# A change to a kernel

A Trainium2 kernel in raw Bass. Each change is traced through the code before it is run; then its result is given, and at the end why.

## The kernel

This version passes the check below. Parts that the changes do not touch are left out, as marked.

~~~python
from contextlib import ExitStack
import concourse.bass as bass
from concourse import mybir
P = 128
BANK = 512
F32, F16, BF16, I32 = mybir.dt.float32, mybir.dt.float16, mybir.dt.bfloat16, mybir.dt.int32
ALU = mybir.AluOpType
ACT = mybir.ActivationFunctionType
AX = mybir.AxisListType
EPS = 1e-5
HEADS, GROUPS = 32, 8
QGROUP = 64
# ... lines 13 to 20 left out
def build_constants(nc, ident, identb, causal, ones, sem):
    zeroed, made = sem("consts_zeroed"), sem("consts_made")
    with nc.Block() as block:
        @block.gpsimd
        def _(pool):
# ... lines 26 to 35 left out
class RowNorm:
    def __init__(self, nc, ctx, sem, name, in_scale, out_scale):
        self.nc = nc
        self.keep, self.root_scale = in_scale ** -2, (in_scale / out_scale) ** 2
        sb = lambda n, s: ctx.enter_context(nc.sbuf_tensor(f"{name}_{n}", s, F32))
# ... lines 41 to 45 left out
    def on_vector(self, dve, r, wait_source, source, target, done):
        nc = self.nc
        for s in range(2):
            wait_source(s)
            rows = source(s)
            half = rows.shape[-1] // 2
            nc.vector.bn_stats(self.stats[:, s, 0, :], rows[:, 0:half])
            nc.vector.bn_stats(self.stats[:, s, 1, :], rows[:, half:]).then_inc(self.stats_done, 1)
        dve.wait_ge(self.stats_done, 2 * r + 2)
        dve.sem_inc(self.stats_seen, 1)
# ... lines 56 to 61 left out
        nc.vector.reciprocal(self.rstd[:], self.root[:]).then_inc(self.rstd_done, 1)
        dve.wait_ge(self.rstd_done, r + 1)
        for s in range(2):
            nc.vector.tensor_scalar(target(s), source(s), self.mv[:, s, 0:1], self.rstd[:, s:s + 1],
                                    ALU.subtract, ALU.mult).then_inc(done, 1)
# ... lines 67 to 70 left out
def project_qk(nc, x, wq, wkv, ident, x_hi, x_lo, w_hi, w_lo, wv_hi, wv_lo, qk_hi, qk_lo, sem):
    T, D = x.shape
    KC = D // P
    QK = qk_hi.shape[0]
    NB, TILES, COLS = T // BANK, BANK // P, QK // P
    VC = wv_hi.shape[2]
    RING = 5
# ... lines 78 to 86 left out
    hi_stored = [sem(f"b_hi_stored{b}") for b in range(RING)]
    lo_stored = [sem(f"b_lo_stored{b}") for b in range(RING)]
    out_scale = QS / (XS * WS)
    with ExitStack() as ctx:
        sb = lambda n, s, d=F32: ctx.enter_context(nc.sbuf_tensor("b_" + n, s, d))
        X, XN = sb("x", [P, TILES, D]), sb("xn", [P, TILES, D])
        W = sb("w", [P, WBUF, D + 2 * VC])
        HI, LO = sb("hi", [P, RING, BANK], F16), sb("lo", [P, RING, BANK], F16)
# ... lines 95 to 114 left out
        def _(sp):
            def load_tile(b, s):
                sp.dma_start(X[:, s, :], x[bass.ds((TILES * b + s) * P, P), :]).then_inc(x_loaded[s], 16)
            def body(b, first, last):
                if not last:
                    for s in range(TILES):
                        sp.wait_ge(norm_done, TILES * b + s + 1)
                        load_tile(b + 1, s)
                for c in range(COLS):
                    r = c % RING
                    sp.wait_ge(hi_done, COLS * b + c + 1)
                    sp.dma_start(qk_hi[c * P:(c + 1) * P, bass.ds(b * BANK, BANK)], HI[:, r, :]
                                 ).then_inc(hi_stored[r], 16)
                    sp.wait_ge(lo_done, COLS * b + c + 1)
                    sp.dma_start(qk_lo[c * P:(c + 1) * P, bass.ds(b * BANK, BANK)], LO[:, r, :]
                                 ).then_inc(lo_stored[r], 16)
            for s in range(TILES):
                load_tile(0, s)
            for i in range(KC):
                if i >= WBUF:
                    sp.wait_ge(w_cut_lo, 3 * (i - WBUF) + 3)
                sp.dma_start(W[:, i % WBUF, 0:D], wq[i * P:(i + 1) * P, :]).then_inc(w_loaded[i % WBUF], 16)
                sp.dma_start(W[:, i % WBUF, D:], wkv[i * P:(i + 1) * P, :]).then_inc(w_loaded[i % WBUF], 16)
# ... lines 138 to 142 left out
        def _(pe):
            def turn(b, s):
                pe.wait_ge(norm_done, TILES * b + s + 1)
                if isinstance(b, int) and b == 0:
# ... lines 147 to 150 left out
                for c in range(KC):
                    last = nc.tensor.transpose(turned_rows(b, s)[:, c * P:(c + 1) * P], XN[:, s, c * P:(c + 1) * P], ident[:])
                last.then_inc(turned, 1)
            def column_chunk(b, c, k):
                wh, wl = (w[:, k, c * P:(c + 1) * P] for w in (w_hi, w_lo))
                xh, xl = (x[:, k, bass.ds(b * BANK, BANK)] for x in (x_hi, x_lo))
                o = PS[:, c % RING, :]
# ... lines 158 to 160 left out
            def body(b, first, last):
                pe.wait_ge(x_cut_lo, TILES * b + TILES)
                if first:
                    for k in range(KC):
                        pe.wait_ge(w_cut_lo, 3 * k + 3)
                        for c in range(RING):
                            done = column_chunk(b, c, k)
                            if k == KC - 1:
                                done.then_inc(product, 1)
                for c in range(COLS):
                    if not (first and c < RING):
                        pe.wait_ge(lo_done, COLS * b + c + 1 - RING)
                        for k in range(KC):
                            done = column_chunk(b, c, k)
                        done.then_inc(product, 1)
                    if c in TURN_AFTER and not last:
                        turn(b + 1, TURN_AFTER[c])
            for s in range(TILES):
                turn(0, s)
            all_blocks(pe, body)
        @block.scalar
        def _(act):
# ... lines 183 to 186 left out
            def body(b, first, last):
                for c in range(COLS):
                    if not (first and c < RING):
                        act.wait_ge(hi_stored[c % RING], 16 * (2 * b + c // RING))
                    act.wait_ge(product, COLS * b + c + 1)
                    nc.scalar.activation(HI[:, c % RING, :], PS[:, c % RING, :], ACT.Copy, scale=out_scale
                                         ).then_inc(hi_done, 1)
                    if not last:
                        if c in NORM_AFTER:
                            norm.on_scalar(act, 2 * (b + 1) + NORM_AFTER[c])
                        if c in TURN_AFTER:
                            cut_tile(b + 1, TURN_AFTER[c])
# ... lines 199 to 202 left out
            for i in range(KC):
                act.wait_ge(w_loaded[i % WBUF], 32 * (i // WBUF) + 32)
                nc.scalar.activation(w_hi[:, i, 0:D], W[:, i % WBUF, 0:D], ACT.Copy, scale=WS).then_inc(w_cut_hi, 1)
                for kind in range(2):
                    nc.scalar.activation(columns(w_hi, wv_hi, i, kind), of_kind(W[:, i % WBUF, D:], kind),
                                         ACT.Copy, scale=WS).then_inc(w_cut_hi, 1)
            all_blocks(act, body)
        @block.vector
        def _(dve):
            def normalise_pair(b, pair):
                at = 2 * pair
                norm.on_vector(dve, 2 * b + pair, lambda s: dve.wait_ge(x_loaded[at + s], 16 * b + 16),
                               lambda s: X[:, at + s, :], lambda s: XN[:, at + s, :], norm_done)
# ... lines 216 to 219 left out
            def body(b, first, last):
                for c in range(COLS):
                    if not (first and c < RING):
                        dve.wait_ge(lo_stored[c % RING], 16 * (2 * b + c // RING))
                    dve.wait_ge(hi_done, COLS * b + c + 1)
                    nc.vector.scalar_tensor_tensor(LO[:, c % RING, :], PS[:, c % RING, :], out_scale,
                                                   HI[:, c % RING, :], ALU.mult, ALU.subtract).then_inc(lo_done, 1)
                    if not last:
                        if c in NORM_AFTER:
                            normalise_pair(b + 1, NORM_AFTER[c])
                        if c in TURN_AFTER:
                            cut_tile(b + 1, TURN_AFTER[c])
            for pair in range(2):
                normalise_pair(0, pair)
            for s in range(TILES):
                cut_tile(0, s)
            for i in range(KC):
                dve.wait_ge(w_cut_hi, 3 * i + 3)
                nc.vector.scalar_tensor_tensor(w_lo[:, i, 0:D], W[:, i % WBUF, 0:D], WS, w_hi[:, i, 0:D],
                                               ALU.mult, ALU.subtract).then_inc(w_cut_lo, 1)
                for kind in range(2):
                    nc.vector.scalar_tensor_tensor(
                        columns(w_lo, wv_lo, i, kind), of_kind(W[:, i % WBUF, D:], kind), WS, columns(w_hi, wv_hi, i, kind),
                        ALU.mult, ALU.subtract).then_inc(w_cut_lo, 1)
            all_blocks(dve, body)
def attend(nc, x_hi, x_lo, wv_hi, wv_lo, qk_hi, qk_lo, v_sb, ident, identb, causal, ones, c_hi, c_lo, sem):
    T = qk_hi.shape[1]
    D = c_hi.shape[1] * P
    HD = D // HEADS
    NT, NB, REP = T // P, T // BANK, HEADS // GROUPS
# ... lines 250 to 319 stand in the diff
        C, R, CN = sb("c", [P, 2, BANK]), sb("r", [P, BANK]), sb("cn", [P, 2, BANK])
        ST, RT = sb("st", [P, BANK]), sb("rt", [P, BANK // HD])
        S1 = ps("s1", [P, REP, BANK])
# ... lines 323 to 432 stand in the diff
                if half == 0 and i >= 2:
                    pe.wait_ge(v_done, i - 1)
                KC = x_hi.shape[1]
                for k in range(half * KC // 2, (half + 1) * KC // 2):
                    xh, xl = (x[:, k, i * P:(i + 1) * P] for x in (x_hi, x_lo))
                    o = S2[:, i % 2, 0:VC]
                    nc.tensor.matmul(o, xh, wv_hi[:, k, :], start=(k == 0), stop=False)
                    nc.tensor.matmul(o, xh, wv_lo[:, k, :], start=False, stop=False)
# ... lines 441 to 620 stand in the diff
    D = KC * P
    PAIRS = T // P // 2
    wo_loaded, bo_loaded = [sem(f"d_wo_loaded{k}") for k in range(KC)], sem("d_bo_loaded")
    wo_cut_hi, wo_cut_lo = sem("d_wo_cut_hi"), sem("d_wo_cut_lo")
    x_loaded, x1_stored = [sem(f"d_x_loaded{s}") for s in range(2)], [sem(f"d_x1_stored{s}") for s in range(2)]
    y_product, y_read, y_normed, x1_done = sem("d_y_product"), sem("d_y_read"), sem("d_y_normed"), sem("d_x1_done")
    norm_done, turned, hi_done, lo_done = sem("d_norm_done"), sem("d_turned"), sem("d_hi_done"), sem("d_lo_done")
    with ExitStack() as ctx:
        sb = lambda n, s, d=F32: ctx.enter_context(nc.sbuf_tensor("d_" + n, s, d))
        WO, BO = sb("wo", [P, 2, D]), sb("bo", [P, D])
        wo_hi, wo_lo = sb("wo_hi", [P, KC, D], F16), sb("wo_lo", [P, KC, D], F16)
        X, Y, X1, XN = (sb(n, [P, 2, D]) for n in ("x", "y", "x1", "xn"))
        y_norm = RowNorm(nc, ctx, sem, "d_y_norm", 1.0, 1.0)
        x_norm = RowNorm(nc, ctx, sem, "d_x_norm", 1.0, XS)
        YP = ctx.enter_context(nc.psum_tensor("d_yp", [P, 2, D], F32))
        XT = ctx.enter_context(nc.psum_tensor("d_xt", [P, 2, D], F32))
        raw = [t[:, s, :] for t in (WO, XN, X1, Y) for s in range(2)]
        assert len(raw) == KC
        block = ctx.enter_context(nc.Block())
        def tokens(i, s):
            return bass.ds((2 * i + s) * P, P)
        @block.sync
        def _(sp):
            def load_rows(i):
                for s in range(2):
                    sp.dma_start(X[:, s, :], x[tokens(i, s), :]).then_inc(x_loaded[s], 16)
# ... lines 647 to 652 left out
            sp.dma_start(BO[:], bo.rearrange("(o n) -> o n", o=1).broadcast_to([P, D])).then_inc(bo_loaded, 16)
            load_rows(0)
            with sp.Fori(0, PAIRS - 1) as i:
# ... lines 656 to 661 left out
        def _(pe):
            def product_chunk(i, s, k):
                ch, cl = (c[:, k, tokens(i, s)] for c in (c_hi, c_lo))
                for stat, w, a, z in ((ch, wo_hi, 1, 0), (ch, wo_lo, 0, 0), (cl, wo_hi, 0, 1)):
                    for n in range(0, D, BANK):
# ... lines 667 to 674 left out
            def turn(i):
                for s in range(2):
                    pe.wait_ge(norm_done, 2 * i + s + 1)
                    for c in range(KC):
                        last = nc.tensor.transpose(XT[:, s, c * P:(c + 1) * P], XN[:, s, c * P:(c + 1) * P],
                                                   ident[:])
# ... lines 681 to 689 left out
            with pe.Fori(2, PAIRS) as i:
# ... lines 691 to 696 left out
        def _(dve):
            def read_product(i, s):
                dve.wait_ge(y_product, 2 * i + s + 1)
                nc.vector.scalar_tensor_tensor(Y[:, s, :], YP[:, s, :], 1.0 / (CS * WS), BO[:],
                                               ALU.mult, ALU.add).then_inc(y_read, 1)
# ... lines 702 to 706 left out
            def body(i, first=False, last=False):
                read_product(i, 1)
                y_norm.on_vector(dve, i, lambda s: dve.wait_ge(y_read, 2 * i + s + 1),
                                 lambda s: Y[:, s, :], lambda s: Y[:, s, :], y_normed)
                if not first:
                    cut_turned(i - 1)
                if not last:
                    dve.wait_ge(x1_done, 2 * i + 1)
                    read_product(i + 1, 0)
                x_norm.on_vector(dve, i, lambda s: dve.wait_ge(x1_done, 2 * i + s + 1),
                                 lambda s: X1[:, s, :], lambda s: XN[:, s, :], norm_done)
            for k in range(KC):
                dve.wait_ge(wo_cut_hi, k + 1)
                nc.vector.scalar_tensor_tensor(wo_lo[:, k, :], raw[k], WS, wo_hi[:, k, :],
                                               ALU.mult, ALU.subtract).then_inc(wo_cut_lo, 1)
            dve.wait_ge(bo_loaded, 16)
            read_product(0, 0)
            body(0, first=True)
# ... lines 725 to 729 left out
        def _(act):
# ... lines 731 to 746 left out
        def _(pool):
            def residual(i, first):
                for s in range(2):
# ... lines 750 to 753 left out
                    nc.gpsimd.tensor_tensor(X1[:, s, :], X[:, s, :], Y[:, s, :], ALU.add).then_inc(x1_done, 1)
# ... lines 755 to 757 left out
def gate_and_up(nc, x2_hi, x2_lo, quantised, ident, wd_hi, wd_lo, h_hi, h_lo, sem):
    KC, T = x2_hi.shape[1], x2_hi.shape[2]
    D = KC * P
    NB = T // BANK
# ... lines 762 to 764 left out
    CHUNKS = FULL + (REST > 0)
# ... lines 766 to 775 left out
    hi_stored, lo_stored = ([sem(f"e_{n}_stored{s}") for s in range(2)] for n in ("hi", "lo"))
    FREE = 2
    with ExitStack() as ctx:
        sb = lambda n, s, d=F32: ctx.enter_context(nc.sbuf_tensor("e_" + n, s, d))
# ... lines 780 to 790 left out
        def number(chunk):
# ... lines 792 to 795 left out
        def after(chunk):
            j, parity = chunk
            return (j, 1) if parity == 0 else (j + 1, 0)
        def weights(chunk, kind):
            j, parity = chunk
            return 6 * j + 3 * parity + kind, (parity + kind) % 2
        def wait_positive(eng, signal, value):
            if not (isinstance(value, int) and value <= 0):
                eng.wait_ge(signal, value)
# ... lines 805 to 807 left out
        def table(t, kind, chunk):
# ... lines 809 to 811 left out
            at = bass.ds(number(chunk) * (P // QGROUP), n // QGROUP)
            return t[kind][:, :, at].unsqueeze(3).broadcast_to([P, KC, n // QGROUP, QGROUP])
        def grouped(ap, kind, chunk):
            rows, packed = extent(kind, chunk)
# ... lines 816 to 819 left out
        def turned_parts(kind, chunk):
# ... lines 821 to 823 left out
            at = (slice(None), kind, chunk[1], slice(None), slice(0, n))
# ... lines 825 to 841 left out
        def _(sp):
# ... lines 843 to 853 left out
            def load(chunk, kind):
                m, slot = weights(chunk, kind)
                n, c = height(chunk), number(chunk)
                rows, packed = extent(kind, chunk)
# ... lines 858 to 882 left out
        def _(pe):
            def prepare(chunk, kind):
                m, slot = weights(chunk, kind)
# ... lines 886 to 896 left out
            def multiply(chunk, coming):
                c, n, parity = number(chunk), height(chunk), chunk[1]
# ... lines 899 to 915 left out
        def _(dve):
            dve.sem_inc(h_done, FREE)
            def unpack(chunk, kind):
                m, slot = weights(chunk, kind)
                rows, packed = extent(kind, chunk)
# ... lines 921 to 930 left out
            def cut(chunk, kind):
                m, _ = weights(chunk, kind)
                psum, hi, lo = turned_parts(kind, chunk)
# ... lines 934 to 949 left out
        def _(act):
            def prepare(chunk, kind):
                m, _ = weights(chunk, kind)
                psum, hi, lo = turned_parts(kind, chunk)
# ... lines 954 to 969 left out
        def _(pool):
# ... lines 971 to 975 left out
            def prepare(chunk, kind):
                m, slot = weights(chunk, kind)
# ... lines 978 to 990 left out
def project_down(nc, h_hi, h_lo, wd_hi, wd_lo, x1_dram, out, sem):
    CHUNKS, D = wd_hi.shape[1], wd_hi.shape[2]
# ... lines 993 to 998 left out
    HALF = CHUNKS // 2
    x_loaded = [sem(f"f_x_loaded{u}") for u in range(2)]
    stored = [sem(f"f_stored{u}") for u in range(2)]
    product, normed, added, cleared = sem("f_product"), sem("f_normed"), sem("f_added"), sem("f_cleared")
    with ExitStack() as ctx:
        sb = lambda n, s, d=F32: ctx.enter_context(nc.sbuf_tensor("f_" + n, s, d))
        H_HI, H_LO = (sb(n, [P, 2, CHUNKS, BLOCK], F16) for n in ("h_hi", "h_lo"))
        X = sb("x", [P, 2, 2, D])
# ... lines 1007 to 1010 left out
        def rows(i, u):
            return bass.ds((2 * i + u) * BLOCK, BLOCK)
        @block.sync
        def _(sp):
# ... lines 1015 to 1045 left out
        def _(pe):
# ... lines 1047 to 1068 left out
        def _(dve):
            def normalise(i, u, first):
                if not first:
                    dve.wait_ge(stored[u], 16 * i)
                norm.on_vector(dve, 2 * i + u, lambda s: dve.wait_ge(product, 4 * i + 2 * u + s + 1),
                               lambda s: YP[:, u, s, :], lambda s: Z[:, u, s, :], normed)
# ... lines 1075 to 1080 left out
        def _(act):
# ... lines 1082 to 1084 left out
        def _(pool):
# ... lines 1086 to 1096 left out
def sandwich_layer(nc, x, wq, wkv, wo, bo, gate_q, up_q, down_q, gate_s, gate_z, up_s, up_z,
                   down_s, down_z, out):
    T, D = x.shape
    NT, KC = T // P, D // P
    VC = wkv.shape[1] // 2
    QK = D + VC
    inter = gate_q.shape[0]
    qk_hi, qk_lo = (nc.dram_tensor(n, (QK, T), F16).ap() for n in ("qk_hi", "qk_lo"))
    h_hi, h_lo = (nc.dram_tensor(n, (inter, T), F16).ap() for n in ("h_hi", "h_lo"))
    x1_dram = nc.dram_tensor("x1_dram", (T, D), F32).ap()
    with ExitStack() as whole:
        def sem(name):
            return whole.enter_context(nc.semaphore(name))
        def tensor(stack, name, shape, dtype, side="left"):
            return stack.enter_context(nc.sbuf_tensor(name, shape, dtype, side=side))
        ident, identb = tensor(whole, "ident", [P, P], F32), tensor(whole, "identb", [P, P], BF16)
        causal, ones = tensor(whole, "causal", [P, P], BF16), tensor(whole, "ones", [P, D // HEADS], F32)
# ... lines 1114 to 1117 left out
                v_sb = tensor(attention, "v_sb", [P, NT, VC], F32, "right")
# ... lines 1119 to 1134 left out
def kernel(**inputs):
# ... lines 1136 to 1141 left out
    for name in INPUTS:
# ... lines 1143 to 1146 left out
        args.append(nc.dram_tensor(name, a.shape, mybir.dt.from_np(a.dtype), kind="ExternalInput").ap())
    args.append(nc.dram_tensor("out", shape[1:], F32, kind="ExternalOutput").ap())
# ... lines 1149 to 1151 left out
~~~

## The check

Each version is built for the chip and then run in the instruction-level simulator with its race detector on. The run must end, and the outputs must be finite and agree with the reference within bounds. A version can fail by a data race, a semaphore race, a deadlock, NaN or inf, wrong values, a read of memory that it has not written, or a refusal by the build. The simulator fills memory that was never written with NaN and refuses most reads of bytes that still belong to an earlier tile. The race detector takes semaphore waits and drains, with what follows from them, as order. Queue order serves between TensorE's matmuls and transposes, except in the row-tile case below; on another engine it does not order a compute instruction's write after an earlier compute instruction's read, whatever the distance. It also counts as data races, when nothing orders them, two engines on one PSUM bank and 32-partition quadrant, reads included; two matmuls from different row tiles of one tiling mode into one bank and quadrant; and two Pool instructions in which different Q7 cores both read or both write the same 16 partitions, the cores being counted from each operand's start partition. A wait on an engine's compute instruction covers its earlier compute instructions. Most reads of SBUF or PSUM bytes last written under another tensor's name are refused, padding included.

## Change 1, to the kernel above

~~~diff
--- before.py
+++ after.py
@@ -250,70 +250,82 @@
     TPB = BANK // P
     STACK = 3 * HD
     RING = 5
+    HALF = BANK // 2
     exp_scale = float(HD) ** -0.5 / MS
     VC = wv_hi.shape[2]
-    assert REP * HD == P and GROUPS % 2 == 0
-    steps = [(b, k) for b in range(NB) for k in range(TPB * (b + 1))]
+    assert REP * HD == P and GROUPS % 2 == 0 and TPB == 4
+    steps, last_of, first_of = [], {}, {}
+    for b in range(NB):
+        first_of[b] = len(steps)
+        d = TPB * b
+        steps += [(b, [(k, 0, BANK, 0)]) for k in range(d + 1)]
+        steps.append((b, [(d + 1, P, 3 * P, 0), (d + 3, 3 * P, P, 3 * P)]))
+        steps.append((b, [(d + 2, 2 * P, 2 * P, 0)]))
+        last_of[b] = len(steps) - 1
     STEPS = len(steps)
-    last_of = {s: b for s, (b, k) in enumerate(steps) if k == TPB * (b + 1) - 1}
-    step_width = [BANK - max(0, k - TPB * b) * P for b, k in steps]
+    step_width = [sum(w for _, _, w, _ in parts) for _, parts in steps]
     TURN = STEPS - 3
-    EARLY = NT // 4
     tiles = [(t, u) for t in range(NT) for u in range(t // TPB + 1)]
     UNITS = len(tiles)
-    SLOTS = UNITS + 1
     def unit_width(tile):
         t, u = tile
         return min(BANK, (t + 1) * P - u * BANK)
     waiting = {w: [tile for tile in tiles if unit_width(tile) == w] for w in range(P, BANK + P, P)}
-    in_step = [[waiting[w].pop(0)] if s < TURN else [] for s, w in enumerate(step_width)]
-    narrow = [s for s in range(TPB, TURN) if step_width[s] < BANK]
-    for w in sorted(waiting, reverse=True):
-        for tile in waiting[w]:
-            in_step[next(s for s in narrow if step_width[s] == w and len(in_step[s]) == 1)].append(tile)
-    units = [tile for row in in_step for tile in row]
-    assert len(units) == UNITS and sorted(units) == tiles
-    first_in = [sum(len(row) for row in in_step[:s]) for s in range(STEPS)]
-    units_in = [range(first_in[s], first_in[s] + len(in_step[s])) for s in range(STEPS)]
-    sums_of_block, place_of, pairs = [], {}, []
+    early_in = [[] for _ in range(STEPS)]
+    late_in = [[] for _ in range(STEPS)]
+    light = [last_of[b] + d for b in range(NB - 1) for d in (3, 5)][:5]
+    for s in range(TURN):
+        if s in light:
+            if waiting[3 * P]:
+                late_in[s].append(waiting[3 * P].pop(0))
+                early_in[s].append(waiting[P].pop(0))
+            else:
+                late_in[s].append(waiting[2 * P].pop(0))
+                early_in[s].append(waiting[2 * P].pop(0))
+        elif s in (last_of[1], last_of[2]):
+            early_in[s].append(waiting[2 * P].pop(0))
+        if not late_in[s]:
+            late_in[s].append(waiting[BANK].pop(0))
+    assert not any(waiting.values()), waiting
+    units = [tile for s in range(STEPS) for tile in early_in[s] + late_in[s]]
+    assert sorted(units) == tiles
+    number = {tile: n for n, tile in enumerate(units)}
+    sums = []
     for b in range(NB):
-        first = TPB * b * (b + 1) // 2
-        last, at = first + TPB * (b + 1) - 1, 0
-        for a in range(first, last, 2):
-            if a + 1 == last or (b == NB - 1 and a == last - 3):
-                alone = [(a, 1), (a + 1, 1)]
-            else:
-                alone = [(a, 2)]
-                pairs.append(a)
-            for first_step, count in alone:
-                at = max(at, first_step + (1 if count == 1 else 4))
-                place_of[first_step] = at
-                sums_of_block.append((b, first_step, count))
-    sum_order = sorted(sums_of_block, key=lambda e: (place_of[e[1]], e[1]))
-    SUMS = len(sum_order)
-    sum_of_step = {a + i: n for n, (_, a, count) in enumerate(sum_order) for i in range(count)}
-    last_sum = {b: max(n for n, e in enumerate(sum_order) if e[0] == b) for b in range(NB)}
-    first_sum = {b: min(n for n, e in enumerate(sum_order) if e[0] == b) for b in range(NB)}
-    def sums_in(s):
-        return [n for n, e in enumerate(sum_order) if place_of[e[1]] == s]
+        first, last = first_of[b], last_of[b]
+        for a in range(first, last - 2, 2):
+            sums += [(b, a, a + 1, 0, a + 3), (b, a, a + 1, 1, a + 4)]
+        sums.append((b, last, None, 1, last + 1))
+        sums += [(b, last - 2, last - 1, 0, last + 2), (b, last - 2, last - 1, 1, last + 2)]
+    sums.sort(key=lambda e: e[4])
+    SUMS = len(sums)
+    pairs = sorted({(a, c) for _, a, c, _, _ in sums if c is not None})
+    first_sum = {b: min(n for n, e in enumerate(sums) if e[0] == b) for b in range(NB)}
+    last_sum = {b: max(n for n, e in enumerate(sums) if e[0] == b) for b in range(NB)}
+    freed_by = {}
+    for n, (_, a, c, _, _) in enumerate(sums):
+        freed_by[a] = n
+        if c is not None:
+            freed_by[c] = n
     added = sem("c_added")
+    part_added = sem("c_part_added")
     sums_done = sem("c_sums_done")
     stack_loaded = [sem(f"c_stack_loaded{p}") for p in range(2)]
     heads_loaded = [sem(f"c_heads_loaded{p}") for p in range(2)]
     max_stored = sem("c_max_stored")
     unit_done, maxed, max_done = sem("c_unit_done"), sem("c_maxed"), sem("c_max_done")
+    turn_done, row_written = sem("c_turn_done"), sem("c_row_written")
     scores_done, exp_done, pv_done = sem("c_scores_done"), sem("c_exp_done"), sem("c_pv_done")
     ctx_read, sum_read, normed = sem("c_ctx_read"), sem("c_sum_read"), sem("c_normed")
     inverted, spread = sem("c_inverted"), sem("c_spread")
-    v_product, v_done, values_ready = sem("c_v_product"), sem("c_v_done"), sem("c_values_ready")
+    v_product, v_done = sem("c_v_product"), sem("c_v_done")
     ctx_hi_done, ctx_lo_done, filled = sem("c_ctx_hi_done"), sem("c_ctx_lo_done"), sem("c_filled")
-    S2_FREE, PROB_FREE, SUM_FREE, C_FREE, CN_FREE = 2, SUMS, 1, 2, 2
+    EARLY = NT // 4
     with ExitStack() as ctx:
         sb = lambda n, s, d=F32: ctx.enter_context(nc.sbuf_tensor("c_" + n, s, d))
         ps = lambda n, s, d=F32: ctx.enter_context(nc.psum_tensor("c_" + n, s, d))
         Q, K = sb("q", [STACK + 1, 2, REP, T], F16), sb("k", [STACK + 1, 2, T], F16)
         QH, KH = sb("qh", [P, 2, T], F16), sb("kh", [P, 2, T], F16)
-        V = sb("v", [P, NT, HD])
         PROB = sb("prob", [P, RING * REP, BANK])
         MAXES, NEGMAX = sb("maxes", [P, REP, NT, NB]), sb("negmax", [P, P])
         MROW = sb("mrow", [NT * REP, P], F16)
@@ -323,110 +335,100 @@
         S2 = ps("s2", [P, 2, BANK])
         CTX, SUM = ps("ctx", [P, BANK]), ps("sum", [P, BANK])
         block = ctx.enter_context(nc.Block())
-        def diagonal(s):
-            b, k = steps[s]
-            return max(0, k - TPB * b) * P, k >= TPB * b
-        def all_groups(eng, body):
-            for parity in range(2):
-                body(0, parity)
-            with eng.Fori(1, GROUPS // 2 - 1) as i:
-                for parity in range(2):
-                    body(i, parity)
-            for parity in range(2):
-                body(GROUPS // 2 - 1, parity)
-        def is_first(g):
-            return isinstance(g, int) and g == 0
-        def is_last(g):
-            return isinstance(g, int) and g == GROUPS - 1
+        def prob(s, lo, hi):
+            return PROB[:, REP * (s % RING):REP * (s % RING + 1), lo:hi]
         @block.sync
         def _(sp):
-            def load_stack(g, buf):
-                qrows, krows = bass.ds(g * P, P), bass.ds(D + g * HD, HD)
+            def load_stack(g):
+                buf = g % 2
+                qrows, krows = slice(g * P, (g + 1) * P), slice(D + g * HD, D + (g + 1) * HD)
                 for row, (qs, ks) in enumerate(((qk_hi, qk_hi), (qk_lo, qk_hi), (qk_hi, qk_lo))):
                     part = slice(row * HD, (row + 1) * HD)
                     sp.dma_start(Q[part, buf], qs[qrows, :].rearrange("(h d) t -> d h t", d=HD)
                                  ).then_inc(stack_loaded[buf], 16)
                     sp.dma_start(K[part, buf], ks[krows, :]).then_inc(stack_loaded[buf], 16)
-            def load_heads(g, buf):
-                sp.dma_start(QH[:, buf, :], qk_hi[bass.ds(g * P, P), :]).then_inc(heads_loaded[buf], 16)
+            def load_heads(g):
+                buf = g % 2
+                sp.dma_start(QH[:, buf, :], qk_hi[g * P:(g + 1) * P, :]).then_inc(heads_loaded[buf], 16)
                 for h in range(REP):
-                    sp.dma_start(KH[h * HD:(h + 1) * HD, buf, :], qk_hi[bass.ds(D + g * HD, HD), :]
+                    sp.dma_start(KH[h * HD:(h + 1) * HD, buf, :], qk_hi[D + g * HD:D + (g + 1) * HD, :]
                                  ).then_inc(heads_loaded[buf], 16)
-            def store_maxima(g, buf):
-                sp.wait_ge(maxed, SLOTS * g + SLOTS)
-                sp.dma_start(Q[STACK:STACK + 1, buf].rearrange("o h (t q) -> o (h t) q", q=P),
+            def store_maxima(g):
+                sp.wait_ge(row_written, g + 1)
+                sp.dma_start(Q[STACK:STACK + 1, g % 2].rearrange("o h (t q) -> o (h t) q", q=P),
                              MROW[:, :]).then_inc(max_stored, 16)
-            load_heads(0, 0)
-            load_stack(0, 0)
-            load_heads(1, 1)
-            store_maxima(0, 0)
-            def body(i, parity):
-                g = 2 * i + parity
-                if is_last(g):
-                    return
-                if not is_first(g):
+            load_heads(0)
+            load_stack(0)
+            load_heads(1)
+            store_maxima(0)
+            for g in range(GROUPS - 1):
+                if g:
                     sp.wait_ge(scores_done, REP * STEPS * g)
-                load_stack(g + 1, 1 - parity)
-                if not (isinstance(g, int) and g >= GROUPS - 2):
-                    sp.wait_ge(maxed, SLOTS * g + SLOTS)
-                    load_heads(g + 2, parity)
-                store_maxima(g + 1, 1 - parity)
-            all_groups(sp, body)
+                load_stack(g + 1)
+                if g < GROUPS - 2:
+                    sp.wait_ge(maxed, 2 * UNITS * (g + 1))
+                    load_heads(g + 2)
+                store_maxima(g + 1)
             sp.wait_ge(max_stored, 16 * GROUPS)
         @block.tensor
         def _(pe):
-            def unit(g, buf, n):
-                t, u = units[n]
-                w = unit_width(units[n])
+            def unit(g, tile):
+                t, u = tile
+                n, buf = number[tile], g % 2
+                w = unit_width(tile)
                 diag = u == t // TPB
-                if not (is_first(g) and n == 0):
-                    pe.wait_ge(maxed, SLOTS * g + n)
-                for h in range(REP):
-                    rows = slice(h * HD, (h + 1) * HD)
-                    last = nc.tensor.matmul(S1[:, h, 0:w], QH[rows, buf, t * P:(t + 1) * P],
-                                            KH[rows, buf, u * BANK:u * BANK + w], start=True, stop=not diag)
-                if diag:
-                    for h in range(REP):
-                        last = nc.tensor.matmul(S1[:, h, w - P:w], identb[:], causal[:], start=False, stop=True)
-                last.then_inc(unit_done, 1)
+                for half in range(2):
+                    if g or n:
+                        pe.wait_ge(maxed, 2 * (UNITS * g + n) - 1 + half)
+                    for h in (2 * half, 2 * half + 1):
+                        rows = slice(h * HD, (h + 1) * HD)
+                        last = nc.tensor.matmul(S1[:, h, 0:w], QH[rows, buf, t * P:(t + 1) * P],
+                                                KH[rows, buf, u * BANK:u * BANK + w], start=True, stop=not diag)
+                    if diag:
+                        for h in (2 * half, 2 * half + 1):
+                            last = nc.tensor.matmul(S1[:, h, w - P:w], identb[:], causal[:], start=False, stop=True)
+                    last.then_inc(unit_done, 1)
             def turn_maxima(g):
                 pe.wait_ge(max_done, g + 1)
-                nc.tensor.transpose(S1[:, 0, 0:P], NEGMAX[:, :], ident[:]).then_inc(unit_done, 1)
-            def scores(g, buf, s, heads):
-                b, k = steps[s]
-                j, diag = diagonal(s)
+                nc.tensor.transpose(S1[:, 0, 0:P], NEGMAX[:, :], ident[:]).then_inc(turn_done, 1)
+            def scores(g, s, heads):
+                b, parts = steps[s]
                 for h in heads:
-                    n = REP * STEPS * g + REP * s + h
-                    pe.wait_ge(exp_done, n - 1 + S2_FREE)
-                    last = nc.tensor.matmul(S2[:, h % 2, j:BANK], K[:, buf, k * P:(k + 1) * P],
-                                            Q[:, buf, h, b * BANK + j:(b + 1) * BANK], start=True, stop=not diag)
-                    if diag:
-                        last = nc.tensor.matmul(S2[:, h % 2, j:j + P], causal[:], identb[:], start=False, stop=True)
+                    n = REP * (STEPS * g + s) + h
+                    if n >= 2:
+                        pe.wait_ge(exp_done, n - 1)
+                    for k, q, w, at in parts:
+                        diag = k >= TPB * b
+                        last = nc.tensor.matmul(S2[:, h % 2, at:at + w], K[:, g % 2, k * P:(k + 1) * P],
+                                                Q[:, g % 2, h, b * BANK + q:b * BANK + q + w],
+                                                start=True, stop=not diag)
+                        if diag:
+                            last = nc.tensor.matmul(S2[:, h % 2, at:at + P], causal[:], identb[:],
+                                                    start=False, stop=True)
                     last.then_inc(scores_done, 1)
             def products(g, s):
-                b, k = steps[s]
-                j, _ = diagonal(s)
-                if s == 0:
-                    pe.wait_ge(values_ready, g + 1)
-                pe.wait_ge(exp_done, REP * STEPS * g + REP * s + REP + S2_FREE)
-                if k == 0:
-                    pe.wait_ge(ctx_read, NB * g + b + SUM_FREE)
-                for h in range(REP):
-                    last = nc.tensor.matmul(CTX[h * HD:(h + 1) * HD, j:BANK], V[:, k, :],
-                                            PROB[:, REP * (s % RING) + h, j:BANK],
-                                            start=(k == 0), stop=(k == TPB * (b + 1) - 1))
+                b, parts = steps[s]
+                pe.wait_ge(exp_done, REP * (STEPS * g + s + 1))
+                if s == first_of[b] and NB * g + b:
+                    pe.wait_ge(ctx_read, NB * g + b)
+                for k, q, w, at in parts:
+                    for h in range(REP):
+                        last = nc.tensor.matmul(CTX[h * HD:(h + 1) * HD, q:q + w], v_sb[:, k, g * HD:(g + 1) * HD],
+                                                prob(s, at, at + w)[:, h, :],
+                                                start=(s == first_of[b]), stop=(s == last_of[b]))
                 last.then_inc(pv_done, 1)
-            def sums(g, place):
-                for n in sums_in(place):
-                    b, s, count = sum_order[n]
-                    j, _ = diagonal(s)
-                    if n == first_sum[b]:
-                        pe.wait_ge(sum_read, NB * g + b + SUM_FREE)
-                    if count == 2:
-                        pe.wait_ge(added, len(pairs) * g + pairs.index(s) + 1)
+            def sums_after(g, s):
+                for n, (b, a, c, half, place) in enumerate(sums):
+                    if place != s:
+                        continue
+                    if n == first_sum[b] and NB * g + b:
+                        pe.wait_ge(sum_read, NB * g + b)
+                    if c is not None:
+                        pe.wait_ge(added, 2 * (len(pairs) * g + pairs.index((a, c))) + half + 1)
+                    at = 0 if c is None else half * HALF
                     for h in range(REP):
-                        last = nc.tensor.matmul(SUM[h * HD:(h + 1) * HD, j:BANK], ones[:],
-                                                PROB[:, REP * (s % RING) + h, j:BANK],
+                        last = nc.tensor.matmul(SUM[h * HD:(h + 1) * HD, half * HALF:(half + 1) * HALF], ones[:],
+                                                prob(a, at, at + HALF)[:, h, :],
                                                 start=(n == first_sum[b]), stop=(n == last_sum[b]))
                     last.then_inc(sums_done, 1)
             def half_value_tile(i, half):
@@ -441,180 +443,176 @@
                     last = nc.tensor.matmul(o, xl, wv_hi[:, k, :], start=False, stop=(k == KC - 1))
                 if half:
                     last.then_inc(v_product, 1)
-            pe.sem_inc(sums_done, PROB_FREE)
             halves = [(i, half) for i in range(NT) for half in range(2)]
             for _ in range(2 * EARLY):
                 half_value_tile(*halves.pop(0))
             pe.wait_ge(heads_loaded[0], 80)
-            for n in range(UNITS):
-                unit(0, 0, n)
+            for tile in units:
+                unit(0, tile)
                 if halves:
                     half_value_tile(*halves.pop(0))
             turn_maxima(0)
             pe.wait_ge(v_done, NT)
-            def body(i, parity):
-                g = 2 * i + parity
-                more = not is_last(g)
-                pe.wait_ge(stack_loaded[parity], 96 * i + 96)
-                pe.wait_ge(max_stored, 16 * g + 16)
+            for g in range(GROUPS):
+                more = g + 1 < GROUPS
+                pe.wait_ge(stack_loaded[g % 2], 96 * (g // 2 + 1))
+                pe.wait_ge(max_stored, 16 * (g + 1))
                 if more:
-                    pe.wait_ge(heads_loaded[1 - parity], 80 * (i + parity) + 80)
+                    pe.wait_ge(heads_loaded[(g + 1) % 2], 80 * ((g + 1) // 2 + 1))
                 for s in range(STEPS):
-                    ns = list(units_in[s]) if more else []
-                    scores(g, parity, s, (0, 1))
+                    scores(g, s, (0, 1))
                     if s:
                         products(g, s - 1)
-                    if ns and s and sums_in(s):
-                        unit(g + 1, 1 - parity, ns.pop(0))
-                    scores(g, parity, s, (2, 3))
-                    sums(g, s)
-                    for n in ns:
-                        unit(g + 1, 1 - parity, n)
-                    if more and s == TURN:
-                        turn_maxima(g + 1)
-                products(g, STEPS - 1)
-                sums(g, STEPS)
-            all_groups(pe, body)
+                    elif g:
+                        products(g - 1, STEPS - 1)
+                    if more:
+                        for tile in early_in[s]:
+                            unit(g + 1, tile)
+                    scores(g, s, (2, 3))
+                    if more:
+                        for tile in late_in[s]:
+                            unit(g + 1, tile)
+                        if s == TURN:
+                            turn_maxima(g + 1)
+                    if g:
+                        sums_after(g - 1, s + STEPS)
+                    sums_after(g, s)
+            products(GROUPS - 1, STEPS - 1)
+            for s in range(STEPS, STEPS + 3):
+                sums_after(GROUPS - 1, s)
         @block.scalar
         def _(act):
-            act.sem_inc(exp_done, S2_FREE)
-            act.sem_inc(ctx_read, SUM_FREE)
             for i in range(NT):
                 act.wait_ge(v_product, i + 1)
                 nc.scalar.activation(v_sb[:, i, :], S2[:, i % 2, 0:VC], ACT.Copy, scale=1.0 / (XS * WS)
                                      ).then_inc(v_done, 1)
-            def read_context(g, b, s):
-                act.wait_ge(pv_done, STEPS * g + s + 1)
-                act.wait_ge(normed, NB * g + b - 1 + C_FREE)
+            def read_context(g, b):
+                n = NB * g + b
+                act.wait_ge(pv_done, STEPS * g + last_of[b] + 1)
+                if n >= 2:
+                    act.wait_ge(normed, n - 1)
                 nc.scalar.activation(C[:, b % 2, :], CTX[:, :], ACT.Copy, scale=CS).then_inc(ctx_read, 1)
-            with act.Fori(0, GROUPS) as g:
+            for g in range(GROUPS):
                 for s in range(STEPS):
-                    j, _ = diagonal(s)
-                    before = sum_of_step[s - RING] + SUMS if s >= RING else sum_of_step[s - RING + STEPS]
-                    act.wait_ge(sums_done, SUMS * g + before + 1)
+                    w = step_width[s]
+                    if s >= RING:
+                        act.wait_ge(sums_done, SUMS * g + freed_by[s - RING] + 1)
+                    elif g:
+                        act.wait_ge(sums_done, SUMS * (g - 1) + freed_by[s - RING + STEPS] + 1)
                     for h in range(REP):
-                        act.wait_ge(scores_done, REP * STEPS * g + REP * s + h + 1)
-                        nc.scalar.activation(PROB[:, REP * (s % RING) + h, j:BANK], S2[:, h % 2, j:BANK], ACT.Exp,
+                        act.wait_ge(scores_done, REP * (STEPS * g + s) + h + 1)
+                        nc.scalar.activation(prob(s, 0, w)[:, h, :], S2[:, h % 2, 0:w], ACT.Exp,
                                              scale=exp_scale).then_inc(exp_done, 1)
-                    if s - 1 in last_of:
-                        read_context(g, last_of[s - 1], s - 1)
-                read_context(g, NB - 1, STEPS - 1)
+                    for b in range(NB - 1):
+                        if s == last_of[b] + 1:
+                            read_context(g, b)
+                    if g and s == 0:
+                        read_context(g - 1, NB - 1)
+            read_context(GROUPS - 1, NB - 1)
         @block.vector
         def _(dve):
-            def unit(g, n):
-                t, u = units[n]
-                dve.wait_ge(unit_done, SLOTS * g + n + 1)
-                nc.vector.tensor_reduce(MAXES[:, :, t, u], S1[:, :, 0:unit_width(units[n])],
-                                        AX.X, ALU.max).then_inc(maxed, 1)
+            def unit(g, tile):
+                t, u = tile
+                n = UNITS * g + number[tile]
+                for half in range(2):
+                    dve.wait_ge(unit_done, 2 * n + half + 1)
+                    heads = slice(2 * half, 2 * half + 2)
+                    nc.vector.tensor_reduce(MAXES[:, heads, t, u], S1[:, heads, 0:unit_width(tile)],
+                                            AX.X, ALU.max).then_inc(maxed, 1)
             def join_maxima(g):
-                dve.wait_ge(maxed, SLOTS * g + UNITS)
+                dve.wait_ge(maxed, 2 * UNITS * (g + 1))
+                if g:
+                    dve.wait_ge(turn_done, g)
                 nc.vector.tensor_reduce(NEGMAX[:, 0:NT * REP], MAXES[:].rearrange("p h t u -> p (h t) u"),
                                         AX.X, ALU.max, negate=True).then_inc(max_done, 1)
             def write_maxima(g):
-                if not is_first(g):
+                if g:
                     dve.wait_ge(max_stored, 16 * g)
-                dve.wait_ge(unit_done, SLOTS * g + SLOTS)
+                dve.wait_ge(turn_done, g + 1)
                 nc.vector.tensor_scalar(MROW[:, :], S1[0:NT * REP, 0, 0:P], 1.0 / MS, None, ALU.mult
-                                        ).then_inc(maxed, 1)
-            dve.sem_inc(sum_read, SUM_FREE)
-            dve.sem_inc(normed, C_FREE)
+                                        ).then_inc(row_written, 1)
+            def invert_piece(g, b, i):
+                n = NB * g + b
+                if i == 0:
+                    dve.wait_ge(sums_done, SUMS * g + last_sum[b] + 1)
+                    nc.vector.transpose(ST[:, :], SUM[:, :]).then_inc(sum_read, 1)
+                elif i == 1:
+                    dve.wait_ge(sum_read, n + 1)
+                    nc.vector.reciprocal(RT[:, :], ST[:, 0:BANK:HD]).then_inc(inverted, 1)
+                elif i == 2:
+                    dve.wait_ge(inverted, n + 1)
+                    if n:
+                        dve.wait_ge(normed, n)
+                    nc.vector.transpose(R[:, :], RT[:].rearrange("p (c o) -> p c o", o=1)
+                                        .broadcast_to([P, BANK // HD, HD])).then_inc(spread, 1)
+                else:
+                    if n >= 2:
+                        dve.wait_ge(ctx_lo_done, n - 1)
+                    dve.wait_ge(ctx_read, n + 1)
+                    dve.wait_ge(spread, n + 1)
+                    nc.vector.tensor_tensor(CN[:, b % 2, :], C[:, b % 2, :], R[:], ALU.mult).then_inc(normed, 1)
             nc.vector.memset(MAXES[:], LEAST)
             nc.vector.memset(NEGMAX[:], 0.0)
             nc.vector.memset(K[STACK:STACK + 1, :, :], MS).then_inc(filled, 1)
             dve.wait_ge(filled, 1)
-            for n in range(UNITS):
-                unit(0, n)
+            for tile in units:
+                unit(0, tile)
             join_maxima(0)
             write_maxima(0)
-            PIECES = 3
-            def invert_piece(g, b, i):
-                n = NB * g + b
-                if i == 0:
-                    dve.wait_ge(sums_done, SUMS * g + last_sum[b] + 1 + PROB_FREE)
-                    nc.vector.transpose(ST[:, :], SUM[:, :]).then_inc(sum_read, 1)
-                elif i == 1:
-                    dve.wait_ge(sum_read, n + 1 + SUM_FREE)
-                    nc.vector.reciprocal(RT[:, :], ST[:, 0:BANK:HD]).then_inc(inverted, 1)
-                else:
-                    dve.wait_ge(inverted, n + 1)
-                    dve.wait_ge(normed, n + C_FREE)
-                    nc.vector.transpose(R[:, :], RT[:].rearrange("p (c o) -> p c o", o=1)
-                                        .broadcast_to([P, BANK // HD, HD])).then_inc(spread, 1)
-            def normalise(g, b):
-                n = NB * g + b
-                dve.wait_ge(ctx_lo_done, n - 1 + CN_FREE)
-                dve.wait_ge(ctx_read, n + 1 + SUM_FREE)
-                dve.wait_ge(spread, n + 1)
-                nc.vector.tensor_tensor(CN[:, b % 2, :], C[:, b % 2, :], R[:], ALU.mult).then_inc(normed, 1)
-            def body(i, parity):
-                g = 2 * i + parity
-                more = not is_last(g)
-                left = [] if is_first(g) else [(g - 1, NB - 1, i) for i in range(PIECES + 1)]
-                def one_piece():
-                    if left:
-                        of, b, i = left.pop(0)
-                        if i < PIECES:
-                            invert_piece(of, b, i)
-                        else:
-                            normalise(of, b)
-                if more:
-                    dve.wait_ge(max_done, g + 1)
+            for g in range(GROUPS):
+                more = g + 1 < GROUPS
                 for s in range(STEPS):
-                    if s - 2 in last_of:
-                        left += [(g, last_of[s - 2], i) for i in range(PIECES + 1)]
-                    one_piece()
+                    for b in range(NB):
+                        i = s - last_of[b] - 3
+                        if 0 <= i < 4:
+                            invert_piece(g, b, i)
+                        elif g and 0 <= i + STEPS < 4:
+                            invert_piece(g - 1, b, i + STEPS)
                     if more:
-                        for n in units_in[s]:
-                            unit(g + 1, n)
-                            if n == UNITS - 1:
-                                join_maxima(g + 1)
+                        for tile in early_in[s] + late_in[s]:
+                            unit(g + 1, tile)
                         if s == TURN:
+                            join_maxima(g + 1)
                             write_maxima(g + 1)
-                assert not left
-            all_groups(dve, body)
-            for i in range(PIECES):
+            for i in range(4):
                 invert_piece(GROUPS - 1, NB - 1, i)
-            normalise(GROUPS - 1, NB - 1)
         @block.gpsimd
         def _(pool):
-            def take_values(g):
-                nc.gpsimd.tensor_copy(V[:, :, :], v_sb[:, :, bass.ds(g * HD, HD)]).then_inc(values_ready, 1)
             def cut_context(g, b):
                 n = NB * g + b
                 at = slice(b * BANK, (b + 1) * BANK)
-                pool.wait_ge(normed, n + 1 + C_FREE)
+                pool.wait_ge(normed, n + 1)
                 nc.gpsimd.tensor_copy(c_hi[:, g, at], CN[:, b % 2, :]).then_inc(ctx_hi_done, 1)
                 pool.wait_ge(ctx_hi_done, n + 1)
                 nc.gpsimd.tensor_tensor(c_lo[:, g, at], CN[:, b % 2, :], c_hi[:, g, at], ALU.subtract
                                         ).then_inc(ctx_lo_done, 1)
-            def add_pair(g, n):
-                a = pairs[n]
-                j, _ = diagonal(a + 1)
+            def add(a, c, lo, hi, shift):
+                one, two = prob(a, lo, hi), prob(c, lo + shift, hi + shift)
+                return nc.gpsimd.tensor_tensor(one, one, two, ALU.add)
+            def add_pair(g, a, c):
                 pool.wait_ge(pv_done, STEPS * g + a + 1)
-                pool.wait_ge(exp_done, REP * (STEPS * g + a + 2) + S2_FREE)
-                for h in range(REP):
-                    one, two = (PROB[:, REP * (t % RING) + h, j:BANK] for t in (a, a + 1))
-                    last = nc.gpsimd.tensor_tensor(one, one, two, ALU.add)
-                last.then_inc(added, 1)
-            pool.sem_inc(ctx_lo_done, CN_FREE)
-            pool.wait_ge(v_done, NT)
-            take_values(0)
-            def body(g, first_group):
+                pool.wait_ge(exp_done, REP * (STEPS * g + c + 1))
+                if len(steps[c][1]) == 1:
+                    for half in range(2):
+                        add(a, c, half * HALF, (half + 1) * HALF, 0).then_inc(added, 1)
+                else:
+                    b = steps[c][0]
+                    add(a, c, P, HALF, -P).then_inc(added, 1)
+                    add(a, c, HALF, BANK, -P).then_inc(part_added, 1)
+                    pool.wait_ge(part_added, NB * g + b + 1)
+                    add(a, c, 3 * P, BANK, 0).then_inc(added, 1)
+            for g in range(GROUPS):
                 cuts = {}
-                for b in range(NB - 1):
-                    last = TPB * (b + 1) * (b + 2) // 2 - 1
-                    cuts[min(a for a in pairs if a >= last + 5)] = (g, b)
-                for n, a in enumerate(pairs):
+                for b in range(NB):
+                    ready = last_of[b] + 6
+                    if ready < STEPS:
+                        cuts[min(a for a, _ in pairs if a + 2 >= ready)] = (g, b)
+                    elif g:
+                        cuts[min(a for a, _ in pairs if a + 2 >= ready - STEPS)] = (g - 1, b)
+                for a, c in pairs:
                     if a in cuts:
                         cut_context(*cuts[a])
-                    add_pair(g, n)
-                    if n == 0 and not first_group:
-                        cut_context(g - 1, NB - 1)
-                pool.wait_ge(pv_done, STEPS * g + STEPS)
-                take_values((g + 1) % GROUPS)
-            body(0, True)
-            with pool.Fori(1, GROUPS) as g:
-                body(g, False)
+                    add_pair(g, a, c)
             cut_context(GROUPS - 1, NB - 1)
 def project_context(nc, c_hi, c_lo, wo, bo, x, x1_dram, ident, x2_hi, x2_lo, sem):
     KC, T = c_hi.shape[1], c_hi.shape[2]
~~~

### Trace

1. Hunks in order.
- Plan: steps become lists of parts (diagonal tiles d+1 and d+3 share one step), with new `early_in`, `late_in`, `sums` and `freed_by`, and `pairs` rebuilt. SUM work is in halves of 256 columns. `V` and the `*_FREE` offsets go. New semaphores are `part_added`, `turn_done` and `row_written`.
- sync: static group loop; maxima store waits on `row_written`.
- tensor: units in two halves of S1; scores by parts in S2; products into CTX from `v_sb`; `sums_after`; last products and sums of a group move into the next group.
- scalar: ring wait through `freed_by`; the last block's `read_context` placed later.
- vector: half reduces; four invert pieces by step.
- gpsimd: adds in halves; `take_values` removed.

2. Sizes. T is not printed. `last_of[2]` needs NB >= 3. With NB=4 the blocks have 4b+3 steps: 3+7+11+15 = 36 = STEPS, TURN=33, `last_of` = 2, 9, 20, 35. Tiles: 40, of which 28 have width 512 and 4 each have 3P, 2P and P. `light` = 5, 7, 12, 14, 23: four take 3P+P, the fifth takes 2P+2P, and steps 9 and 20 take one 2P each. Full units: 33-5 = 28. The asserts hold. NB=3 would leave one full tile over (14 slots for 15), so NB=4 fits the planner.

3. Do packed scores lose a part? Part d+1 goes to S2 cols 0:384, with the causal add at 0:128. Part d+3 then uses `start=True` at 384:512, which by the Trainium skill's page on PSUM clears the bank's bits and leaves the data. Nothing accumulates into the first part afterwards, so both survive.

4. SUM halves. For b=0 the first sum is (2, None, half 1) at place 3, with start. Half 0 at place 4 meets cleared bits and overwrites, and half 1 adds. For b=1 the places are 6, 7, 8, 9, 10, 11, 11. Step `last` stores q 256:512 at cols 0:256, and `at = 0 if c is None` matches. SUM reuse: DVE piece 0 of block 0 comes at step 5 and the first sum of block 1 at place 6, which waits `sum_read`. Closed.

5. Pool adds. For c packed, a[P:2P] += c[0:P], a[2P:4P] += c[P:3P], then a[3P:4P] += c[3P:4P]. The third rewrites bytes of the second, and `pool.wait_ge(part_added, NB * g + b + 1)` separates them (one increment per block). The write over PE's read of slot a waits on `pv_done`. The adds total two increments of `added` per pair, matching `2 * (...) + half + 1`.

6. Units. Half 0 of unit N waits maxed >= 2N-1 (previous unit's first half), half 1 waits 2N. The reduce reads banks 0-1 or 2-3, so no shared bank. The transpose into S1 bank 0 follows `max_done`, itself after all reduces. The next group's units follow `max_stored`, which follows `row_written`. The transposed read therefore finishes first.

7. Removed `dve.wait_ge(max_done, g + 1)`: does the next unit overwrite MAXES while `join_maxima` reads it? `write_maxima` waits `turn_done`, which PE raises after `max_done`. That closes it. The NEGMAX rewrite has `dve.wait_ge(turn_done, g)`. ST, RT and R are guarded by `inverted`, `spread` and `normed`. C and CN each have waits at distance two.

8. `v_sb` replaces V: PE waits `v_done` NT before the group loop and nobody rewrites it. CTX: products(first_of[b]) waits `ctx_read` NB*g+b. For group 1 step 0 that is 4, raised by `read_context(0, 3)`, after scalar step 0; PE needs it at step 1. No cycle.

9. PROB ring inside a group. Slot = s % 5. Scalar step s waits for the sum freeing s-5. For pair (3,4) the last sum is place 7, so step 8 waits on PE step 7. For `last`=9 the place is 10, and step 14 waits on it. For (7,8) the place is 11, and step 12 waits on it. Ordered, with no deadlock.

10. PROB ring across groups. The slot uses the local s: `return PROB[:, REP * (s % RING):REP * (s % RING + 1), lo:hi]`. The old STEPS was 4+8+12+16 = 40, a multiple of 5, so group-local numbering continued the ring. Now 36 % 5 = 1. Group 1 step 0 uses slot 0. Its last occupant is group 0 step 35 (35 % 5 = 0). The wait is `freed_by[s - RING + STEPS]` = `freed_by[31]`, and step 31 sits in slot 1. Does some other wait protect slot 0?

11. Who reads step 35's slot? PE in g=1, s=0 issues `scores(g, s, (0, 1))`, then `products(g - 1, STEPS - 1)`, reading slot 0 cols 0:256, then scores (2, 3), then `sums_after(g - 1, 36)`, which reads slot 0 again. Scalar for g=1, s=0, h=0 waits:
- sums_done for `freed_by[31]`, whose sum is at place 35, before those products;
- scores_done >= 145, raised by the score matmul before products(0, 35).
Then it writes slot 0 head 0, cols 0:512, by Exp. No wait on `pv_done` for 36 steps or on the sum of place 36 precedes it; `read_context(0, 3)` comes after the four exps. For h=2 the scores follow the products in PE order, but the place-36 sum still comes later. So heads 0 and 1 race with the product reads, and heads 2 and 3 race with the SUM read.

12. Can the score waits hide it? `exp_done` holds PE for scalar, not scalar for PE; the products wait 144, which is satisfied before exp 145 starts. The two accesses are free in either order. At s=4, slot 4 was held by step 34 with sum place 37, while the wait is on `freed_by[35]`, place 36. Place 37's sum reads slot 3 (a=33), while slot 4 is read by the pool add. Its `added` wait belongs to place 37, but s=3 waited `freed_by[34]`, place 37, earlier on the same queue, so s=4 is covered. Steps 1 to 3 are also covered (31 and 32 share place 35; 33 and 34 share 37).

13. Pool order. Cuts fall at a=7, 14, 25, and a=3 of the next group. `normed` for (g-1, 3) comes from DVE step 5, which needs PE only up to earlier work. No cycle is seen, so the run reaches group 1.

14. Weighing. The planner asserts hold, no illegal operand was found, and group 0 is ordered. The fault is the ring wrap, 36 steps on 5 slots: at g=1, s=0, scalar writes over slot 0 while PE's products and sum of step 35 are unordered with it. Wrong values could follow from the same overwrite, but the unordered access exists on every schedule. A data race on PROB is forecast.

Verdict before the run: it fails with a data race (chance of passing: 4 in 100).

### Result

The version failed with a data race.

~~~text
RaceCondition: Single-core race (core 0)
WRITE(c_prob) without proper synchronization with prior op READ(c_prob) which is PE instruction #2439, but this WRITE is only synchronized with PE instructions through #2436.
Prior Instruction I-3809 :  PE Matmult wait:S[c_exp_done]>=144 out=[dt.float32@c_ctx_set+256:[[512, 32], [1, 256]]] in=[dt.float32@c_prob_set:[[10240, 128], [1, 256]], dt.float32@v_sb_set+3584:[[4096, 128], [1, 32]]] start_tensor_calc=False stop_tensor_calc=True tile_size=(128, 32) tile_position=(0, 0) 
Current Instruction I-11272 : ACT Activation wait:S[c_scores_done]>=145 out=[dt.float32@c_prob_set:[[10240, 128], [1, 512]]] in=[dt.float32@c_s2_set:[[1024, 128], [1, 512]], 0, 0.0006905339660024879, 0] func=ActivationFunctionType.Exp  update:S[c_exp_done]++1
~~~

## Trying a fix

Steps 10 and 11 found this: I-3809 is the product of step 35 on slot 0 (`c_exp_done>=144`), and I-11272 is the next group's first Exp (`c_scores_done>=145`). Numbering slots by `STEPS * g + s` makes the existing `freed_by` waits name the slot's real occupant.

~~~diff
--- before.py
+++ after.py
@@ -415,5 +415,5 @@
                     for h in range(REP):
                         last = nc.tensor.matmul(CTX[h * HD:(h + 1) * HD, q:q + w], v_sb[:, k, g * HD:(g + 1) * HD],
-                                                prob(s, at, at + w)[:, h, :],
+                                                prob(STEPS * g + s, at, at + w)[:, h, :],
                                                 start=(s == first_of[b]), stop=(s == last_of[b]))
                 last.then_inc(pv_done, 1)
@@ -429,5 +429,5 @@
                     for h in range(REP):
                         last = nc.tensor.matmul(SUM[h * HD:(h + 1) * HD, half * HALF:(half + 1) * HALF], ones[:],
-                                                prob(a, at, at + HALF)[:, h, :],
+                                                prob(STEPS * g + a, at, at + HALF)[:, h, :],
                                                 start=(n == first_sum[b]), stop=(n == last_sum[b]))
                     last.then_inc(sums_done, 1)
@@ -502,5 +502,5 @@
                     for h in range(REP):
                         act.wait_ge(scores_done, REP * (STEPS * g + s) + h + 1)
-                        nc.scalar.activation(prob(s, 0, w)[:, h, :], S2[:, h % 2, 0:w], ACT.Exp,
+                        nc.scalar.activation(prob(STEPS * g + s, 0, w)[:, h, :], S2[:, h % 2, 0:w], ACT.Exp,
                                              scale=exp_scale).then_inc(exp_done, 1)
                     for b in range(NB - 1):
@@ -587,6 +587,6 @@
                 nc.gpsimd.tensor_tensor(c_lo[:, g, at], CN[:, b % 2, :], c_hi[:, g, at], ALU.subtract
                                         ).then_inc(ctx_lo_done, 1)
-            def add(a, c, lo, hi, shift):
-                one, two = prob(a, lo, hi), prob(c, lo + shift, hi + shift)
+            def add(g, a, c, lo, hi, shift):
+                one, two = prob(STEPS * g + a, lo, hi), prob(STEPS * g + c, lo + shift, hi + shift)
                 return nc.gpsimd.tensor_tensor(one, one, two, ALU.add)
             def add_pair(g, a, c):
@@ -595,11 +595,11 @@
                 if len(steps[c][1]) == 1:
                     for half in range(2):
-                        add(a, c, half * HALF, (half + 1) * HALF, 0).then_inc(added, 1)
+                        add(g, a, c, half * HALF, (half + 1) * HALF, 0).then_inc(added, 1)
                 else:
                     b = steps[c][0]
-                    add(a, c, P, HALF, -P).then_inc(added, 1)
-                    add(a, c, HALF, BANK, -P).then_inc(part_added, 1)
+                    add(g, a, c, P, HALF, -P).then_inc(added, 1)
+                    add(g, a, c, HALF, BANK, -P).then_inc(part_added, 1)
                     pool.wait_ge(part_added, NB * g + b + 1)
-                    add(a, c, 3 * P, BANK, 0).then_inc(added, 1)
+                    add(g, a, c, 3 * P, BANK, 0).then_inc(added, 1)
             for g in range(GROUPS):
                 cuts = {}
~~~

The slot of each step was last used exactly five steps earlier, also across groups, and the sum named by `freed_by` follows its product reads and pool adds. Scalar steps 0 to 4 wait for places 35, 35, 37, 37 and 36, which the tensor queue reaches by its step 1, so no cycle appears. All four callers of `prob` use the same number and no space is added. A second fault in later groups or in left-out lines is the remaining risk; a pass is likely. Chance of passing: 86 in 100.

The patched version passed the check.

The pass confirms that the recorded race is gone and that no further fault shows in later groups; the patched version was not run on a chip. The patch cures the fault. It adds no wait and gives up no part of the change: the five slots and the packed steps stay. All callers of `prob` had to change together, and `C` and `CN`, indexed by `b % 2`, need no such mend with four blocks per group.

## Why change 1 failed

The slot came from the step number inside the group, while the wait in `freed_by[s - RING + STEPS]` counts five steps back in the running sequence. By the code's arithmetic the two agree only if STEPS is a multiple of RING. The original 40 steps were, so the same wait protected the slot.

The Trainium skill's architecture page says that engines synchronise only through semaphores, so a chip could overwrite probabilities before PE reads them (not run).

The trace in hindsight. The forecast was right. Step 10 decided it with "Now 36 % 5 = 1", and step 11 named the pair reported. NB = 4 in step 2 was inferred from the planner's asserts, since T is not printed; the message supports it, as the `v_sb` row of 4096 elements is 16 tiles of 256. The second conflict in step 11, the Exps of heads 2 and 3 against the place-36 sum, follows from the code but is not named by the message; the patched version's slot numbering removes it too. The code cleared in steps 3 to 9 and 13 stays in the patched version, apart from the slot number, and the check passed it.

To carry over. When a change alters the number of steps per group in a ring indexed by the local step, check that the release wait still covers the last accesses of the step that really held the slot. A wait that counts one ring depth back does so if the count is a multiple of the ring depth, or if the slot also uses the running number; otherwise the wait must follow the slot's real last occupant. Trace the first steps of the second group.
